# A change to a kernel

A Trainium2 kernel in raw Bass. Each change is traced through the code before it is run; then its result is given, and at the end why.

## The inputs

From the reference program:

~~~python
kernel_name = 'mk_early_fusion_embed_d1_tok_img768_r4_8785c7'
~~~

The reference program's inputs, by name, type and shape:

~~~text
x: float32 [64, 3, 224, 224]
x_txt: int32 [64, 77]
L0_tok_W: float32 [192, 768]
L0_tok_b: float32 [192]
L0_tok_class_token: float32 [192]
L0_tok_pos_emb: float32 [197, 192]
L0_txt_emb: float32 [8000, 192]
L0_txt_Wq: float32 [64, 192]
L0_txt_bq: float32 [192]
L0_txt_Wk: float32 [64, 192]
L0_txt_bk: float32 [192]
L0_txt_Wv: float32 [64, 192]
L0_txt_bv: float32 [192]
L0_txt_Wf: float32 [192, 192]
L0_txt_bf: float32 [192]
L0_txt_g1: float32 [192]
L0_txt_b1: float32 [192]
L0_txt_g2: float32 [192]
L0_txt_b2: float32 [192]
L0_attn_Wq: float32 [192, 256]
L0_attn_Wk: float32 [192, 256]
L0_attn_Wv: float32 [192, 256]
L0_attn_Wo: float32 [256, 192]
L0_attn_Wg: float32 [192, 192]
L0_ffn_ln_w: float32 [192]
L0_ffn_w_router: float32 [192, 16]
L0_ffn_wi: float32 [16, 192, 768]
L0_ffn_wo: float32 [16, 768, 192]
~~~

## The kernel

This version passes the check below. Parts that the changes do not touch are left out, as marked.

~~~python
from contextlib import ExitStack
import numpy as np
import concourse.bass as bass
from concourse import mybir
F32 = mybir.dt.float32
I32 = mybir.dt.int32
BF16 = mybir.dt.bfloat16
ALU = mybir.AluOpType
ACT = mybir.ActivationFunctionType
AX = mybir.AxisListType
ds = bass.ds
BATCH = 64
TXT = 77
IMG = 196
SEQ = 1 + IMG + TXT
D = 192
D0, D1 = 128, 64
VOCAB = 8000
PATCH = 768
KP = PATCH // 128
TH = 12
# ... lines 22 to 30 stand in the diff
LN_EPS = 1e-5
C_OFF = (0, 99, 197)
C_LEN = (99, 98, 77)
CH = 99
NC_ = 3
PADT = C_OFF[2] + CH
KD = D // 96
AH, AD = 4, 64
DIM = AH * AD
AT0, AT1, AT2 = 0, SEQ, SEQ + (SEQ - C_OFF[1])
ATW = AT2 + C_LEN[2]
EXP = 16
# ... lines 43 to 51 left out
class Chain:
    def __init__(self, engine, sem):
        self.engine, self.sem, self.base, self.n = engine, sem, 0, 0
    def step(self, instruction):
        instruction.then_inc(self.sem, 1)
        self.n += 1
    def settle(self):
        self.engine.wait_ge(self.sem, self.base + self.n)
    def enter(self, offset):
        self.outer, self.base, self.n = (self.base + self.n, self.base + self.n + offset, 0)
# ... lines 62 to 64 left out
        self.base, self.n = self.start + per_turn * turns, 0
class Scope:
    def __init__(self, nc, ctx, prefix):
        self.nc, self.ctx, self.prefix = nc, ctx, prefix
    def sb(self, name, shape, dt=F32):
        return self.ctx.enter_context(self.nc.sbuf_tensor(f"{self.prefix}_{name}", shape, dt))
    def ps(self, name, shape, dt=F32):
        return self.ctx.enter_context(self.nc.psum_tensor(f"{self.prefix}_{name}", shape, dt))
    def sem(self, name):
        return self.ctx.enter_context(self.nc.semaphore(f"{self.prefix}_{name}"))
def text_phase(nc, io, txt, ident, sems):
    with ExitStack() as ctx:
        S = Scope(nc, ctx, "t")
        S.sem = lambda name: sems.sem(f"t_{name}")
        h = S.sb("h", [128, 2, BATCH * TXT])
        ids = S.sb("ids", [TXT, BATCH], I32)
# ... lines 81 to 104 stand in the diff
        rstd = S.sb("rstd", [128, 2])
        minus_half = S.sb("minus_half", [128, 2])
        shift = S.sb("shift", [128, 2])
        aff1 = S.sb("aff1", [128, 2, 2])
        aff2 = S.sb("aff2", [128, 2, 2])
        tb = S.sb("tb", [128, 2, 2, FCOL])
# ... lines 111 to 141 stand in the diff
            sp.dma_start(pos[:], io["pos"]).then_inc(loaded, 16)
            sp.dma_start(wqk[:], io["wqk"]).then_inc(loaded, 16)
            sp.dma_start(wv[:], io["wv"]).then_inc(loaded, 16)
# ... lines 145 to 228 stand in the diff
                        q = 2 * j + par
                        act.wait_ge(u_ready, layer * FSTEPS + q + 1)
                        act.activation(tb[:, par, 0, :], h[:, 0, ds(q * FCOL, FCOL)], ACT.Identity,
                                       scale=aff1[:, 0, 0:1], bias=aff1[:, 1, 0:1])
                        act.activation(tb[0:D1, par, 1, :], h[0:D1, 1, ds(q * FCOL, FCOL)], ACT.Identity,
                                       scale=aff1[0:D1, 0, 1:2], bias=aff1[0:D1, 1, 1:2]).then_inc(t_ready, 1)
            act.wait_ge(aff2_ready, LAYERS + 1)
            with act.Fori(0, BATCH // 2) as j:
                for par in range(2):
                    b = 2 * j + par
                    act.wait_ge(y_stored, b + 1)
                    act.activation(tb[:, par, 0, 0:TXT], h[:, 0, cols(b)], ACT.Identity,
                                   scale=aff2[:, 0, 0:1], bias=aff2[:, 1, 0:1])
                    act.activation(tb[0:D1, par, 1, 0:TXT], h[0:D1, 1, cols(b)], ACT.Identity,
                                   scale=aff2[0:D1, 0, 1:2], bias=aff2[0:D1, 1, 1:2]).then_inc(y_ready, 1)
# ... lines 244 to 319 stand in the diff
                        lo, hi = tb[:, par, 0, :], tb[0:D1, par, 1, :]
                        pe.matmul(ps_s[:, par, 0:FCOL], wf[:, 0, 0:D0], lo, start=True, stop=False)
                        pe.matmul(ps_s[:, par, 0:FCOL], wf[0:D1, 1, 0:D0], hi, start=False, stop=True)
                        pe.matmul(ps_s[0:D1, 2 + par, 0:FCOL], wf[:, 0, D0:D], lo, start=True, stop=False)
                        pe.matmul(ps_s[0:D1, 2 + par, 0:FCOL], wf[0:D1, 1, D0:D], hi, start=False, stop=True).then_inc(f_ready, 1)
            with pe.Fori(0, BATCH // 2) as j:
                for par in range(2):
                    pe.wait_ge(y_ready, 2 * j + par + 1)
                    pe.transpose(ps_s[0:TXT, par, 0:D0], tb[:, par, 0, 0:TXT], ident[:])
                    pe.transpose(ps_s[0:TXT, par, D0:D], tb[0:D1, par, 1, 0:TXT], ident[0:D1, 0:D1]).then_inc(y_turned, 1)
        @block.vector
# ... lines 331 to 337 stand in the diff
            ch.step(dve.tensor_scalar(ids_low[:], ids[:], 0.0, float(VOCAB), ALU.is_lt, ALU.mult))
            ch.settle()
            ch.step(dve.tensor_tensor(ids_wrapped[:], ids[:], ids_low[:], ALU.add))
            ch.settle()
            dve.tensor_scalar(ids_ok[:], ids_wrapped[:], 0.0, float(VOCAB - 1), ALU.max, ALU.min).then_inc(ids_ready, 1)
            dve.memset(aff2[:, 0, :], 1.0)
            ch.step(dve.memset(aff2[:, 1, :], 0.0))
            ch.step(dve.memset(mv[:], 1.0))
            ch.settle()
# ... lines 347 to 393 stand in the diff
                ch.settle()
                dve.tensor_scalar(var_eps[:], mv[:, :, 1], BN_EPS, None, ALU.add).then_inc(var_ready, 1)
                dve.wait_ge(rstd_ready, n)
                ch.step(dve.tensor_tensor(aff[:, 0, :], vecs[:, which, :], rstd[:], ALU.mult))
                ch.settle()
# ... lines 399 to 424 stand in the diff
                with dve.Fori(0, FSTEPS // 2) as j:
                    for par in range(2):
                        q = 2 * j + par
                        ch.base, ch.n = base + done + q, 0
                        dve.wait_ge(f_ready, layer * FSTEPS + q + 1)
                        dve.scalar_tensor_tensor(out=h[:, 0, ds(q * FCOL, FCOL)], in0=ps_s[:, par, 0:FCOL], scalar=vecs[:, 0, 0:1],
                                                 in1=tb[:, par, 0, :], op0=ALU.add, op1=ALU.add)
                        ch.step(dve.scalar_tensor_tensor(out=h[0:D1, 1, ds(q * FCOL, FCOL)], in0=ps_s[0:D1, 2 + par, 0:FCOL],
                                                         scalar=vecs[0:D1, 0, 1:2], in1=tb[0:D1, par, 1, :], op0=ALU.add, op1=ALU.add))
                        ch.settle()
                        dve.bn_stats(out=stats[:, 0, ds(q, 1), :], in_=h[:, 0, ds(q * FCOL, FCOL)])
                        dve.bn_stats(out=stats[0:D1, 1, ds(q, 1), :], in_=h[0:D1, 1, ds(q * FCOL, FCOL)]).then_inc(u_ready, 1)
                ch.base, ch.n = base, done + FSTEPS
                dve.wait_ge(u_ready, (layer + 1) * FSTEPS + 2)
                dve.sem_inc(passed_dve, 1)
# ... lines 440 to 442 left out
            with dve.Fori(0, BATCH // 2) as j:
                for par in range(2):
                    b = 2 * j + par
                    dve.wait_ge(y_turned, b + 1)
                    dve.tensor_copy(txt[:, ds(b, 1), :], ps_s[0:TXT, par, 0:D]).then_inc(y_stored, 1)
def carry(engine, sem):
    engine.sem_inc(sem, 1)
def fusion_phase(nc, io, out, txt, ident, rows_dram, table_dram, run, sems):
    with ExitStack() as ctx:
        S = Scope(nc, ctx, "f")
        S.sem = lambda name: sems.sem(f"f_{name}")
# ... lines 454 to 456 left out
        bias = S.sb("bias", [CH, 2, D])
        wq = S.sb("wq", [96, KD, DIM])
        wk = S.sb("wk", [96, KD, DIM])
        wv = S.sb("wv", [96, KD, DIM])
# ... lines 461 to 466 left out
        ones = S.sb("ones", [CH, CH], BF16)
        rank = S.sb("rank", [CH, NC_, EXP])
        minus_half = S.sb("minus_half", [CH, NC_])
# ... lines 470 to 494 left out
        eq, less, ex = (S.sb(n, [CH, NC_, EXP]) for n in ("eq", "less", "ex"))
        esum = S.sb("esum", [CH, NC_])
        ranked = S.sb("ranked", [CH, NC_, EXP])
        first = S.sb("first", [CH, NC_])
# ... lines 499 to 505 left out
        loaded, made, filled = S.sem("loaded"), S.sem("made"), S.sem("filled")
        xk_in = [S.sem("xk_in0"), S.sem("xk_in1")]
        rows_out = [S.sem("rows_out0"), S.sem("rows_out1")]
        slots_out = [S.sem("slots_out0"), S.sem("slots_out1")]
        (tok_done, h_ready, text_ready, var1, rstd1, ln1, xT_turned, xT_lo, xT_hi, qk_done, qk_read, fm,
         vg_done, vg_ready, at_done, masked, num_done, o_ready, oT_turned, oT_ready, oT_high, y_done, h2_ready,
         var2, rstd2, rms_ready, l_ready, normed, base_ready, nT_turned, nT_ready, lg_done, ex_in, ex_ready,
         rp_ready, hot_ready, cum_done, slots_ready, ob_ready, pool_chain, chain, passed_dve, passed_pool) = (S.sem(n) for n in (
# ... lines 514 to 518 left out
        LOADS = 12
        MADE = 13
        def turns(engine, turn):
            for i in range(4):
                turn(i, i, i >= 0, i >= 1, i >= 2, i >= 3)
            with engine.Fori(0, BATCH // 4 - 1) as j:
                for k in range(4):
                    turn(4 * j + 4 + k, k, True, True, True, True)
            for i in range(BATCH, BATCH + 3):
                turn(i, i % 4, False, i - 1 < BATCH, i - 2 < BATCH, True)
        passed_sp = S.sem("passed_sp")
# ... lines 530 to 532 left out
        def _(sp):
            sp.dma_start(wt[:], io["w_tok"]).then_inc(loaded, 16)
            sp.dma_start(posb[:], io["pos_emb"]).then_inc(loaded, 16)
            sp.dma_start(bias[:], io["tok_bias"]).then_inc(loaded, 16)
            for t, n in ((wq, "a_wq"), (wk, "a_wk"), (wv, "a_wv"), (wg, "a_wg")):
                sp.dma_start(t[:], io[n].rearrange("(k p) n -> p k n", p=96)).then_inc(loaded, 16)
            sp.dma_start(wo[:], io["a_wo"].rearrange("(k p) n -> p k n", p=128)).then_inc(loaded, 16)
            sp.dma_start(wr[:], io["w_router"].rearrange("(k p) n -> p k n", p=96)).then_inc(loaded, 16)
            sp.dma_start(lnw[:], io["ln_w"].partition_broadcast(CH)).then_inc(loaded, 16)
            sp.dma_start(mask[:], io["mask"]).then_inc(loaded, 16)
            sp.dma_start(rank[:], io["rank"]).then_inc(loaded, 16)
            sp.wait_ge(made, MADE)
            sp.dma_start(table_dram.rearrange("(p n) o -> p (n o)", p=128), pad_ids[:]).then_inc(filled, 16)
            def load_patches(b, p2):
                sp.wait_ge(tok_done, b + 1)
                carry(sp, passed_sp)
                sp.dma_start(xk[:, p2, :, :].rearrange("p k t -> p (k t)"),
                             io["patches"][ds(b, 1), :, :].rearrange("b p n -> (b p) n")).then_inc(xk_in[p2], 16)
            def store_rows(b, q):
                sp.wait_ge(ob_ready, b + 1)
                carry(sp, passed_sp)
                for n in range(NC_):
                    rows = slice(0, C_LEN[n])
                    sp.dma_start(rows_v[ds(b, 1), C_OFF[n]:C_OFF[n] + C_LEN[n], :].rearrange("b t n -> (b t) n"),
                                 rt[rows, q, n, :]).then_inc(rows_out[q], 16)
                    sp.dma_start(out[ds(b, 1), C_OFF[n]:C_OFF[n] + C_LEN[n], :].rearrange("b t n -> (b t) n"),
                                 ob[rows, q, n, :]).then_inc(rows_out[q], 16)
# ... lines 560 to 573 left out
        def _(pool):
# ... lines 575 to 580 left out
            pool.memset(minus_half[:], -0.5).then_inc(made, 1)
            pool.memset(ones[:], 1.0).then_inc(made, 1)
            pool.iota(tid[:], [[CH, NC_]], base=0, channel_multiplier=1, allow_small_or_imprecise_dtypes=True).then_inc(made, 1)
            pool.wait_ge(made, MADE)
            pool.wait_ge(loaded, 16 * LOADS)
            pool.wait_ge(filled, 16)
            ch = Chain(pool, pool_chain)
            def turn(i, p4, a, b1, b2, c):
                p2 = p4 % 2
                if a:
                    if not isinstance(i, int) or i >= 4:
                        pool.wait_ge(l_ready, i - 3)
                    pool.tensor_copy(h[0:TXT, p4, 2, :], txt[:, ds(i, 1), :].rearrange("p b n -> p (b n)")).then_inc(text_ready, 1)
                if c:
                    pool.wait_ge(var2, i - 2)
                    pool.tensor_tensor(rs2[:], ve2[:], minus_half[:], ALU.pow).then_inc(rstd2, 1)
                    pool.wait_ge(rstd2, i - 2)
                    ch.step(pool.tensor_tensor(ms1[:], mv2[:, :, 1], rs2[:], ALU.mult))
                    ch.settle()
                    ch.step(pool.tensor_tensor(ms2[:], ms1[:], rs2[:], ALU.mult))
                    ch.settle()
                    carry(pool, passed_pool)
                    ch.step(pool.tensor_scalar(ms3[:], ms2[:], 1e-6, None, ALU.add))
                    ch.settle()
                    pool.tensor_tensor(rms[:], ms3[:], minus_half[:], ALU.pow).then_inc(rms_ready, 1)
                if a:
                    pool.wait_ge(var1, i + 1)
                    pool.tensor_tensor(rs1[:], ve1[:], minus_half[:], ALU.pow).then_inc(rstd1, 1)
                if c:
                    q = 1 - p2
                    pool.wait_ge(normed, i - 2)
                    pool.tensor_tensor(rt[:, q, :, D:2 * D], h[:, (p4 + 1) % 4, :, :], ln2[:], ALU.add).then_inc(base_ready, 1)
                    pool.wait_ge(rp_ready, i - 2)
                    carry(pool, passed_pool)
                    for n in range(NC_):
                        mm = pool.tensor_scalar(ob[:, q, n, :], rt[:, q, n, 0:D], rt[:, q, n, 2 * D:2 * D + 1], None, ALU.mult)
                    ch.step(mm)
                    ch.settle()
                    pool.tensor_tensor(ob[:, q, :, :], ob[:, q, :, :], rt[:, q, :, D:2 * D], ALU.add).then_inc(ob_ready, 1)
                    pool.wait_ge(slots_ready, i - 1)
                    carry(pool, passed_pool)
                    for n in range(NC_):
                        rows = slice(0, C_LEN[n])
                        pool.indirect_dma_start(
                            out=table_dram, out_offset=bass.IndirectOffsetOnAxis(ap=slot[rows, q, n:n + 1], axis=0),
                            in_=tid_i[rows, q, n:n + 1], in_offset=None,
                            bounds_check=EXP * REGION - 1, oob_is_err=False).then_inc(slots_out[q], 16)
# ... lines 628 to 630 left out
            done = ch.n
# ... lines 632 to 642 left out
        def _(act):
            act.wait_ge(made, MADE)
            def turn(i, p4, a, b1, b2, c):
                p2 = p4 % 2
                if b1:
                    q = 1 - p2
                    for n in range(4):
                        act.wait_ge(qk_done, 4 * (i - 1) + n + 1)
                        act.wait_ge(fm, 4 * (i - 1) + n + 1)
                        act.activation(e_sb[:, n, :], B[3 + n][:, 0:SEQ], ACT.Exp)
                        act.activation(r_sb[:, n, :], B[3 + n][:, 0:SEQ], ACT.Relu).then_inc(qk_read, 1)
                if c:
                    act.wait_ge(nT_turned, i - 2)
                    act.activation(nT[:, 0, 0:SEQ], B[1][0:96, 0:SEQ], ACT.Copy)
                    act.activation(nT[:, 1, 0:SEQ], B[2][0:96, 0:SEQ], ACT.Copy).then_inc(nT_ready, 1)
                if b1:
                    act.wait_ge(vg_done, 4 * (i - 1) + 1)
                    act.activation(va[:, q, 0:2, :, 0:AD], B[3][0:CH, :].rearrange("p (c h e) -> p c h e", c=2, h=AH), ACT.Copy)
                    act.wait_ge(vg_done, 4 * (i - 1) + 2)
                    act.activation(va[:, q, 2, :, 0:AD], B[4][0:CH, 0:DIM].rearrange("p (h e) -> p h e", h=AH), ACT.Copy)
                    act.wait_ge(vg_done, 4 * (i - 1) + 3)
                    act.activation(th[:, q, 0:2, :], B[5][0:CH, 0:2 * D].rearrange("p (c n) -> p c n", c=2), ACT.Tanh, scale=0.5)
                    act.wait_ge(vg_done, 4 * (i - 1) + 4)
                    act.activation(th[:, q, 2, :], B[6][0:CH, 0:D], ACT.Tanh, scale=0.5).then_inc(vg_ready, 1)
                if c:
                    act.wait_ge(ex_in, i - 2)
                    act.activation(ex[:], less[:], ACT.Exp).then_inc(ex_ready, 1)
                if a:
                    act.wait_ge(xT_turned, i + 1)
                    act.activation(xT[:, p2, 0, 0:SEQ], B[1][0:96, 0:SEQ], ACT.Copy).then_inc(xT_lo, 1)
                if b2:
                    act.wait_ge(oT_turned, i - 1)
                    act.activation(oT[:, 0, 0:SEQ], B[1][:, 0:SEQ], ACT.Copy).then_inc(oT_ready, 1)
            turns(act, turn)
        @block.tensor
        def _(pe):
# ... lines 679 to 689 left out
            def turned(source):
# ... lines 691 to 762 left out
            def turn(i, p4, a, b1, b2, c):
# ... lines 764 to 813 left out
        def _(dve):
# ... lines 815 to 828 left out
            def turn(i, p4, a, b1, b2, c):
# ... lines 830 to 880 left out
                if b2:
                    for n in range(8):
                        hh, part = 2 * (n // 4) + n % 2, (n % 4) // 2
# ... lines 884 to 959 left out
            done = ch.n
# ... lines 961 to 969 left out
def moe_phase(nc, io, out, ident, rows_dram, table_dram, run, sems):
    with ExitStack() as ctx:
        S = Scope(nc, ctx, "m")
        S.sem = lambda name: sems.sem(f"m_{name}")
# ... lines 974 to 992 left out
        g = S.sb("rows", [TILE, N3, ROW])
# ... lines 994 to 1002 left out
        loaded, small, made, tiles_ready = S.sem("loaded"), S.sem("small"), S.sem("made"), S.sem("tiles_ready")
# ... lines 1004 to 1033 left out
        def _(pool):
# ... lines 1035 to 1037 left out
            def gather(t, j, p):
# ... lines 1039 to 1044 left out
                pool.indirect_dma_start(
                    out=g[:, p, :], out_offset=None, in_=rows_dram,
                    in_offset=bass.IndirectOffsetOnAxis(ap=ids_g[:, p:p + 1], axis=0),
# ... lines 1048 to 1075 left out
        def _(act):
# ... lines 1077 to 1083 left out
            def x_copy(t):
# ... lines 1085 to 1087 left out
                act.activation(xr[D1:128, 1, :], ps_x[0:D1, TILE:2 * TILE], ACT.Copy).then_inc(x_ready, 1)
            act.sem_inc(x_ready, 1)
# ... lines 1090 to 1100 left out
        def _(pe):
            pe.wait_ge(loaded, 48)
            pe.wait_ge(tiles_ready, 1)
            def turn_x(t, j, p):
# ... lines 1105 to 1107 left out
                pe.transpose(ps_x[0:D1, TILE:2 * TILE], g[:, p, D0:D], ident[:]).then_inc(x_turned, 1)
# ... lines 1109 to 1153 left out
        def _(dve):
            ch = Chain(dve, chain)
            dve.sem_inc(y_ready, 3)
# ... lines 1157 to 1188 left out
            dve.sem_inc(tiles_ready, 1)
# ... lines 1190 to 1195 left out
            def finish(t, j, p):
# ... lines 1197 to 1199 left out
                dve.scalar_tensor_tensor(out=ob[:, p, :], in0=ps_y[:, 0:D], scalar=g[:, p, 2 * D:2 * D + 1], in1=g[:, p, D:2 * D],
                                         op0=ALU.mult, op1=ALU.add).then_inc(y_ready, 1)
# ... lines 1202 to 1220 left out
def build(nc, io, out):
    with ExitStack() as ctx:
        S = Scope(nc, ctx, "g")
        rows_dram = nc.dram_tensor("token_rows", [BATCH * SEQ, ROW], F32, kind="Internal").ap()
        table_dram = nc.dram_tensor("expert_table", [TABLE, 1], I32, kind="Internal").ap()
        ident = S.sb("ident", [128, 128])
        run = S.sb("run", [CH, EXP])
        made = S.sem("made")
        with nc.Block() as block:
            @block.gpsimd
            def _(pool):
                pool.memset(ident[:], 0.0).then_inc(made, 1)
# ... lines 1233 to 1241 left out
def layout(inputs):
# ... lines 1243 to 1246 left out
    r["emb"] = a["L0_txt_emb"]
    p, i = np.meshgrid(np.arange(TXT), np.arange(D // 2))
    pe = np.zeros((TXT, D), f)
    pe[:, ::2] = np.sin(p / 2500 ** (2 * i / D)).T
    pe[:, 1::2] = np.cos(p / 2500 ** (2 * i / D)).T
    pos = np.zeros((128, 2, TXT), f)
    pos[:, 0] = pe.T[0:D0]
    pos[0:D1, 1] = pe.T[D0:D]
    r["pos"] = pos
    wqk = np.zeros((SLICE + 1, 2, 3, 4, 32), f)
    for s, n in enumerate("qk"):
# ... lines 1258 to 1275 stand in the diff
    patches[:, :, :, 1:1 + IMG] = x.transpose(0, 2, 1, 3)
    r["patches"] = patches.reshape(BATCH, 128, KP * 2 * CH)
    r["w_tok"] = a["L0_tok_W"].T.reshape(KP, 128, D).transpose(1, 0, 2)
    pe = np.zeros((2 * CH, D), f)
    pe[0:1 + IMG] = a["L0_tok_pos_emb"]
    r["pos_emb"] = pe.reshape(2, CH, D).transpose(1, 0, 2)
    tb = np.zeros((2 * CH, D), f)
    tb[0] = a["L0_tok_class_token"]
    tb[1:1 + IMG] = a["L0_tok_b"]
    r["tok_bias"] = tb.reshape(2, CH, D).transpose(1, 0, 2)
    for n in ("Wq", "Wk", "Wv", "Wo", "Wg"):
# ... lines 1287 to 1299 left out
def kernel(**inputs):
# ... lines 1301 to 1304 left out
    io = {k: nc.dram_tensor(f"in_{k}", v.shape, mybir.dt.from_np(v.dtype), kind="ExternalInput").ap()
# ... lines 1306 to 1310 left out
~~~

## The check

Each version is built for the chip and then run in the instruction-level simulator with its race detector on. The run must end, and the outputs must be finite and agree with the reference within bounds. A version can fail by a data race, a semaphore race, a deadlock, NaN or inf, wrong values, a read of memory that it has not written, or a refusal by the build. The simulator fills memory that was never written with NaN and refuses most reads of bytes that still belong to an earlier tile.

## Change 1, to the kernel above

~~~diff
--- before.py
+++ after.py
@@ -22,9 +22,8 @@
 HD = D // TH
 SLICE = D // 3
 LAYERS = 2
-HS = TH * TXT
-HHALF = HS // 2
-VA = TH * (HD + 1)
+HHALF = TH * TXT // 2
+GATHERS = 4
 FCOL = 4 * TXT
 FSTEPS = BATCH // 4
 BN_EPS = 1e-5
@@ -81,24 +80,22 @@
         ids_low = S.sb("ids_low", [TXT, BATCH])
         ids_wrapped = S.sb("ids_wrapped", [TXT, BATCH])
         ids_ok = S.sb("ids_ok", [TXT, BATCH], I32)
-        ids_now = S.sb("ids_now", [TXT, 2], I32)
-        rows = S.sb("rows", [TXT, 2, D])
+        ids_now = S.sb("ids_now", [TXT, 2, GATHERS], I32)
+        rows = S.sb("rows", [TXT, 2, GATHERS, D])
         pos = S.sb("pos", [128, 2, TXT])
         wqk = S.sb("wqk", [SLICE + 1, 2, 3, 128])
-        wv = S.sb("wv", [SLICE + 1, VA])
+        wv = S.sb("wv", [SLICE + 1, D])
         wf = S.sb("wf", [128, 2, D])
         vecs = S.sb("vecs", [128, 5, 2])
-        hs = S.sb("hs", [SLICE + 1, 3, TXT])
-        q_sb = S.sb("q", [128, 2, 3, TXT])
-        k_sb = S.sb("k", [128, 2, 3, TXT])
-        v_sb = S.sb("v", [TXT, 2, VA])
+        hs = S.sb("hs", [SLICE + 1, 2, 3, 2 * TXT])
+        q_sb = S.sb("q", [128, 2, 3, 2 * TXT])
+        k_sb = S.sb("k", [128, 2, 3, 2 * TXT])
+        v_sb = S.sb("v", [TXT, 4, 2 * D])
         top = S.sb("top", [TXT, 4, 3])
-        less = S.sb("less", [TXT, 4, 3, TXT])
-        probs = S.sb("probs", [TXT, 4, 3, TXT])
+        rsum = S.sb("rsum", [TXT, 2, 4, 3])
+        rinv = S.sb("rinv", [TXT, 2, 4, 3])
+        probs = S.sb("probs", [TXT, 2, 4, 3, TXT])
         pt = S.sb("pt", [TXT, TH, TXT])
-        rsum = S.sb("rsum", [TXT, TH])
-        o_sb = S.sb("o", [TXT, TH, HD])
-        ot = S.sb("ot", [128, 2, TXT])
         stats = S.sb("stats", [128, 2, BATCH, 6])
         mv = S.sb("mv", [128, 2, 2])
         var_eps = S.sb("var_eps", [128, 2])
@@ -111,31 +108,40 @@
         ps_s = S.ps("scores", [128, 4, 512])
         ps_pt = S.ps("probsT", [128, 2, 512])
         ps_qk = S.ps("qk", [128, 512])
-        ps_vo = S.ps("vo", [128, 512])
-        q_ps = ps_qk[:, 0:3 * TXT]
-        k_ps = ps_qk[:, 3 * TXT:6 * TXT]
-        v_ps = ps_vo[0:TXT, 0:VA]
-        o_ps = ps_vo[0:TXT, 256:256 + VA].rearrange("p (h e) -> p h e", h=TH)
-        ot_ps = ps_pt[:, 0, 0:2 * TXT].rearrange("p (c t) -> p c t", c=2)
+        ps_o = S.ps("mixed", [128, 512])
+        v_ps = ps_s[0:TXT, 3, 3 * TXT:3 * TXT + D]
+        o_ps = ps_o[:, 0:2 * TXT].rearrange("p (c t) -> p c t", c=2)
         loaded, const_ready = S.sem("loaded"), S.sem("const_ready")
         ids_ready, ids_copied = S.sem("ids_ready"), S.sem("ids_copied")
         gathered = [S.sem("gathered0"), S.sem("gathered1")]
-        rows_turned, embedded = S.sem("rows_turned"), S.sem("embedded")
+        rows_turned, embedded, v_cleared = S.sem("rows_turned"), S.sem("embedded"), S.sem("v_cleared")
         aff1_ready, aff2_ready = S.sem("aff1_ready"), S.sem("aff2_ready")
         var_ready, rstd_ready = S.sem("var_ready"), S.sem("rstd_ready")
-        staged, qk_projected, v_projected = S.sem("staged"), S.sem("qk_projected"), S.sem("v_projected")
-        qk_ready, v_ready = S.sem("qk_ready"), S.sem("v_ready")
-        scored, shifted, probs_ready = S.sem("scored"), S.sem("shifted"), S.sem("probs_ready")
-        turned, pt_low, pt_high = S.sem("turned"), S.sem("pt_low"), S.sem("pt_high")
-        mixed, normed, o_turned = S.sem("mixed"), S.sem("normed"), S.sem("o_turned")
-        ot_ready, z_ready = S.sem("ot_ready"), S.sem("z_ready")
+        base_low, base_high = S.sem("base_low"), S.sem("base_high")
+        staged, projected, projection_read = S.sem("staged"), S.sem("projected"), S.sem("projection_read")
+        v_projected, v_read = S.sem("v_projected"), S.sem("v_read")
+        inverted = S.sem("inverted")
+        scored, topped, exp_done, normed = S.sem("scored"), S.sem("topped"), S.sem("exp_done"), S.sem("normed")
+        turned, pt_ready, mixed, added, z_ready = (S.sem("turned"), S.sem("pt_ready"), S.sem("mixed"), S.sem("added"),
+                                                   S.sem("z_ready"))
         t_ready, f_ready, u_ready = S.sem("t_ready"), S.sem("f_ready"), S.sem("u_ready")
         y_ready, y_turned, y_stored = S.sem("y_ready"), S.sem("y_turned"), S.sem("y_stored")
         dve_chain, passed_dve, passed_pool = S.sem("dve_chain"), S.sem("passed_dve"), S.sem("passed_pool")
         def cols(b):
             return ds(b * TXT, TXT)
+        def turns(engine, n0, pair0, turn):
+            for b in range(4):
+                turn(n0 + b, b, pair0 + b // 2, b)
+            with engine.Fori(0, BATCH // 4 - 2) as j:
+                for k in range(4):
+                    turn(n0 + 4 * j + 4 + k, 4 * j + 4 + k, pair0 + 2 * j + 2 + k // 2, k)
+            for b in range(BATCH - 4, BATCH):
+                turn(n0 + b, b, pair0 + b // 2, b % 4)
+        def within(b, ahead):
+            return not isinstance(b, int) or b + ahead < BATCH
+        PAIRS = BATCH // 2
         block = ctx.enter_context(nc.Block())
-        LOADS = 8
+        LOADS = 9
         @block.sync
         def _(sp):
             sp.dma_start(ids[:], io["ids"]).then_inc(loaded, 16)
@@ -145,84 +151,86 @@
             sp.dma_start(wf[:, 0, :], io["Wf"][0:D0, :]).then_inc(loaded, 16)
             sp.dma_start(wf[0:D1, 1, :], io["Wf"][D0:D, :]).then_inc(loaded, 16)
             sp.dma_start(vecs[:], io["vecs"]).then_inc(loaded, 16)
-            sp.dma_start(hs[SLICE:SLICE + 1, :, :], io["ones"]).then_inc(loaded, 16)
+            for par in range(2):
+                sp.dma_start(hs[SLICE:SLICE + 1, par, :, :], io["ones"]).then_inc(loaded, 16)
         @block.gpsimd
         def _(pool):
             pool.memset(minus_half[:], -0.5).then_inc(const_ready, 1)
             pool.wait_ge(const_ready, 1)
-            pool.wait_ge(ids_ready, 1)
-            with pool.Fori(0, BATCH // 2) as j:
+            with pool.Fori(0, BATCH // (2 * GATHERS)) as j:
                 for par in range(2):
-                    pool.wait_ge(rows_turned, 2 * j + par + 1)
-                    pool.tensor_copy(ids_now[:, par:par + 1], ids_ok[:, ds(2 * j + par, 1)]).then_inc(ids_copied, 1)
+                    b = 2 * GATHERS * j + par * GATHERS
+                    pool.wait_ge(rows_turned, b + GATHERS)
+                    pool.tensor_copy(ids_now[:, par, :], ids_ok[:, ds(b, GATHERS)]).then_inc(ids_copied, 1)
                     pool.wait_ge(ids_copied, 2 * j + par + 1)
                     pool.sem_inc(passed_pool, 1)
-                    pool.indirect_dma_start(
-                        out=rows[:, par, :], out_offset=None, in_=io["emb"],
-                        in_offset=bass.IndirectOffsetOnAxis(ap=ids_now[:, par:par + 1], axis=0),
-                    ).then_inc(gathered[par], 16)
-            for n in range(2 * LAYERS):
-                pool.wait_ge(var_ready, n + 1)
-                pool.tensor_tensor(rstd[:], var_eps[:], minus_half[:], ALU.pow).then_inc(rstd_ready, 1)
+                    for g in range(GATHERS):
+                        pool.indirect_dma_start(
+                            out=rows[:, par, g, :], out_offset=None, in_=io["emb"],
+                            in_offset=bass.IndirectOffsetOnAxis(ap=ids_now[:, par, g:g + 1], axis=0),
+                        ).then_inc(gathered[par], 16)
+            def stage(pair, first_batch, par):
+                c = ds(first_batch * TXT, 2 * TXT)
+                pool.tensor_copy(hs[0:SLICE, par, 0, :], h[0:SLICE, 0, c])
+                pool.tensor_copy(hs[0:SLICE, par, 1, :], h[SLICE:D0, 0, c])
+                pool.tensor_copy(hs[0:SLICE, par, 2, :], h[0:D1, 1, c]).then_inc(staged, 1)
+            def turn(n, b, pair, p4):
+                if p4 % 2 and within(b, 4):
+                    pool.wait_ge(v_projected, n + 1)
+                    stage(pair + 2, b + 3, p4 // 2)
+                for r in range(4):
+                    pool.wait_ge(inverted, 4 * n + r + 1)
+                    pool.tensor_tensor(probs[:, p4 % 2, r, :, :], probs[:, p4 % 2, r, :, :],
+                                       rinv[:, p4 % 2, r, :].unsqueeze(2).to_broadcast([TXT, 3, TXT]),
+                                       ALU.mult).then_inc(normed, 1)
+            with pool.Fori(0, LAYERS) as layer:
+                pool.wait_ge(base_low, layer + 1)
+                pool.wait_ge(base_high, layer + 1)
+                stage(layer * PAIRS, 0, 0)
+                stage(layer * PAIRS + 1, 2, 1)
+                turns(pool, layer * BATCH, layer * PAIRS, turn)
+                for k in range(2):
+                    pool.wait_ge(var_ready, 2 * layer + k + 1)
+                    pool.tensor_tensor(rstd[:], var_eps[:], minus_half[:], ALU.pow).then_inc(rstd_ready, 1)
         @block.scalar
         def _(act):
             act.wait_ge(loaded, 16 * LOADS)
-            def stage(n, b, layer):
-                act.activation(hs[0:SLICE, 0, :], h[0:SLICE, 0, cols(b)], ACT.Identity,
-                               scale=aff2[0:SLICE, 0, 0:1], bias=aff2[0:SLICE, 1, 0:1])
-                act.activation(hs[0:SLICE, 1, :], h[SLICE:D0, 0, cols(b)], ACT.Identity,
-                               scale=aff2[SLICE:D0, 0, 0:1], bias=aff2[SLICE:D0, 1, 0:1])
-                act.activation(hs[0:SLICE, 2, :], h[0:D1, 1, cols(b)], ACT.Identity,
-                               scale=aff2[0:D1, 0, 1:2], bias=aff2[0:D1, 1, 1:2]).then_inc(staged, 1)
-            def qk_relu(n, par):
-                act.wait_ge(qk_projected, n + 1)
-                act.activation(q_sb[:, par, :, :], q_ps.rearrange("p (c t) -> p c t", c=3), ACT.Relu)
-                act.activation(k_sb[:, par, :, :], k_ps.rearrange("p (c t) -> p c t", c=3), ACT.Relu).then_inc(qk_ready, 1)
+            def turn(n, b, pair, p4):
+                par = p4 % 2
+                for r in range(4):
+                    act.wait_ge(topped, 4 * n + r + 1)
+                    for c in range(3):
+                        e = act.activation(probs[:, par, r, c, :], ps_s[0:TXT, r, c * TXT:(c + 1) * TXT], ACT.Exp,
+                                           bias=top[:, r, c:c + 1], accum_out=rsum[:, par, r, c:c + 1])
+                    e.then_inc(exp_done, 1)
+                if within(b, 1):
+                    v_relu(n + 1, (p4 + 1) % 4)
+                if within(b, 2):
+                    (k_relu if par else q_relu)(pair + 1, (p4 // 2 + 1) % 2)
+            def q_relu(pair, par):
+                act.wait_ge(projected, 2 * pair + 1)
+                act.activation(q_sb[:, par, :, :], ps_qk[:, 0:6 * TXT].rearrange("p (c t) -> p c t", c=3), ACT.Relu,
+                               scale=float(D) ** -0.5).then_inc(projection_read, 1)
+            def k_relu(pair, par):
+                act.wait_ge(projected, 2 * pair + 2)
+                act.activation(k_sb[:, par, :, :], ps_qk[:, 0:6 * TXT].rearrange("p (c t) -> p c t", c=3),
+                               ACT.Relu).then_inc(projection_read, 1)
             def v_relu(n, par):
                 act.wait_ge(v_projected, n + 1)
-                act.activation(v_sb[:, par, :], v_ps, ACT.Relu).then_inc(v_ready, 1)
-            def pt_copy(n):
-                act.wait_ge(turned, n + 1)
-                act.activation(pt[:, 0:TH // 2, :], ps_pt[0:TXT, 0, 0:HHALF].rearrange("p (h t) -> p h t", h=TH // 2),
-                               ACT.Copy).then_inc(pt_low, 1)
-            def exps(n):
-                act.wait_ge(shifted, n + 1)
-                act.activation(probs[:], less[:], ACT.Exp, scale=float(D) ** -0.5).then_inc(probs_ready, 1)
-            def ot_add(n):
-                act.wait_ge(o_turned, n + 1)
-                act.wait_ge(z_ready, n + 1)
-                act.activation(ot[:, 0, :], ot_ps[:, 0, :], ACT.Identity, bias=aff2[:, 1, 0:1])
-                act.activation(ot[0:D1, 1, :], ot_ps[0:D1, 1, :], ACT.Identity, bias=aff2[0:D1, 1, 1:2]).then_inc(ot_ready, 1)
-            def turn(n, b, par, first=False, stage_next=True, project_next=True):
-                if not first:
-                    pt_copy(n - 1)
-                if project_next:
-                    qk_relu(n + 1, 1 - par)
-                exps(n)
-                if not first:
-                    ot_add(n - 1)
-                if project_next:
-                    v_relu(n + 1, 1 - par)
-                if stage_next:
-                    stage(n + 2, b + 2, None)
-            act.sem_inc(ot_ready, 1)
+                v4 = v_ps.rearrange("p (g two d) -> p g two d", two=2, d=HD)
+                to = v_sb[:, par, :].rearrange("p (g w) -> p g w", w=4 * HD)
+                act.activation(to[:, :, 0:HD], v4[:, :, 0, :], ACT.Relu)
+                act.activation(to[:, :, 3 * HD:4 * HD], v4[:, :, 1, :], ACT.Relu).then_inc(v_read, 1)
+            act.wait_ge(v_cleared, 1)
             with act.Fori(0, LAYERS) as layer:
-                n0 = layer * BATCH
+                n0, pair0 = layer * BATCH, layer * PAIRS
                 act.wait_ge(aff2_ready, layer + 1)
-                stage(n0, 0, layer)
-                qk_relu(n0, 0)
+                act.activation(h[:, 0, :], h[:, 0, :], ACT.Identity, scale=aff2[:, 0, 0:1],
+                               bias=aff2[:, 1, 0:1]).then_inc(base_low, 1)
+                q_relu(pair0, 0)
+                k_relu(pair0, 0)
                 v_relu(n0, 0)
-                stage(n0 + 1, 1, layer)
-                turn(n0, 0, 0, first=True)
-                with act.Fori(0, BATCH // 2 - 2) as j:
-                    for k in range(2):
-                        b = 2 * j + 1 + k
-                        turn(n0 + b, b, (1 + k) % 2)
-                turn(n0 + BATCH - 3, BATCH - 3, 1)
-                turn(n0 + BATCH - 2, BATCH - 2, 0, stage_next=False)
-                turn(n0 + BATCH - 1, BATCH - 1, 1, stage_next=False, project_next=False)
-                pt_copy(n0 + BATCH - 1)
-                ot_add(n0 + BATCH - 1)
+                turns(act, n0, pair0, turn)
                 act.wait_ge(aff1_ready, layer + 1)
                 with act.Fori(0, FSTEPS // 2) as j:
                     for par in range(2):
@@ -244,76 +252,73 @@
         @block.tensor
         def _(pe):
             pe.wait_ge(loaded, 16 * LOADS)
-            pe.sem_inc(rows_turned, 2)
-            with pe.Fori(0, BATCH // 2) as j:
+            pe.sem_inc(rows_turned, 2 * GATHERS)
+            with pe.Fori(0, BATCH // (2 * GATHERS)) as j:
                 for par in range(2):
-                    pe.wait_ge(gathered[par], 16 * j + 16)
-                    pe.wait_ge(embedded, 2 * j + par + 1)
-                    pe.transpose(ps_s[:, par, 0:TXT], rows[:, par, 0:D0], ident[0:TXT, 0:TXT])
-                    pe.transpose(ps_s[0:D1, par, TXT:2 * TXT], rows[:, par, D0:D], ident[0:TXT, 0:TXT]).then_inc(rows_turned, 1)
-            def project_qk(n):
-                pe.wait_ge(staged, n + 1)
-                for s, out in ((0, q_ps), (1, k_ps)):
+                    pe.wait_ge(gathered[par], GATHERS * (16 * j + 16))
+                    for g in range(GATHERS):
+                        pe.wait_ge(embedded, 2 * GATHERS * j + par * GATHERS + g + 1)
+                        pe.transpose(ps_s[:, g % 2, 0:TXT], rows[:, par, g, 0:D0], ident[0:TXT, 0:TXT])
+                        pe.transpose(ps_s[0:D1, g % 2, TXT:2 * TXT], rows[:, par, g, D0:D], ident[0:TXT, 0:TXT]).then_inc(rows_turned, 1)
+            def project(pair, par, which):
+                pe.wait_ge(staged, pair + 1)
+                for c in range(3):
+                    mm = pe.matmul(ps_qk[:, 2 * c * TXT:2 * (c + 1) * TXT], wqk[:, which, c, :], hs[:, par, which, :],
+                                   start=True, stop=True)
+                mm.then_inc(projected, 1)
+            def project_v(par, k):
+                pe.matmul(v_ps, hs[:, par, 2, k * TXT:(k + 1) * TXT], wv[:], start=True, stop=True).then_inc(v_projected, 1)
+            def scores(n, p4, r):
+                g, t = slice(32 * r, 32 * r + 32), slice((p4 % 2) * TXT, (p4 % 2 + 1) * TXT)
+                for c in range(3):
+                    mm = pe.matmul(ps_s[0:TXT, r, c * TXT:(c + 1) * TXT], q_sb[g, p4 // 2, c, t], k_sb[g, p4 // 2, c, t],
+                                   start=True, stop=True)
+                mm.then_inc(scored, 1)
+            def turn_probs(n, p4):
+                for r in range(4):
+                    pe.wait_ge(normed, 4 * n + r + 1)
                     for c in range(3):
-                        mm = pe.matmul(out[:, c * TXT:(c + 1) * TXT], wqk[:, s, c, :], hs[:, s, :], start=True, stop=True)
-                mm.then_inc(qk_projected, 1)
-            def project_v():
-                pe.matmul(v_ps, hs[:, 2, :], wv[:], start=True, stop=True).then_inc(v_projected, 1)
-            def scores(n, par):
-                pe.wait_ge(qk_ready, n + 1)
-                for c in range(3):
-                    for r in range(4):
-                        g = slice(32 * r, 32 * r + 32)
-                        mm = pe.matmul(ps_s[0:TXT, r, c * TXT:(c + 1) * TXT],
-                                       q_sb[g, par, c, :], k_sb[g, par, c, :], start=True, stop=True)
-                mm.then_inc(scored, 1)
-            def turn_probs(n):
-                pe.wait_ge(probs_ready, n + 1)
-                pe.wait_ge(ot_ready, n + 1)
-                for hh in range(TH):
-                    a, c = divmod(hh, 6)
-                    mm = pe.transpose(ps_pt[0:TXT, a, c * TXT:(c + 1) * TXT], probs[:, hh % 4, hh // 4, :], ident[0:TXT, 0:TXT])
-                mm.then_inc(turned, 1)
-            def mix(n, par, v_next):
-                pe.wait_ge(pt_low, n + 1)
-                pe.wait_ge(pt_high, n + 1)
-                pe.wait_ge(v_ready, n + 1 + v_next)
-                for hh in range(TH):
-                    mm = pe.matmul(o_ps[:, hh, :], pt[:, hh, :], v_sb[:, par, hh * (HD + 1):(hh + 1) * (HD + 1)],
-                                   start=True, stop=True)
+                        hh = 3 * (r % 2) + c
+                        mm = pe.transpose(ps_pt[0:TXT, r // 2, hh * TXT:(hh + 1) * TXT], probs[:, p4 % 2, r, c, :], ident[0:TXT, 0:TXT])
+                    if r % 2:
+                        mm.then_inc(turned, 1)
+            def mix(n, p4):
+                pe.wait_ge(added, n + 1)
+                for half in range(2):
+                    pe.wait_ge(pt_ready, 2 * n + half + 1)
+                    for c in range(3):
+                        g = 2 * c + half
+                        for k in range(2):
+                            mm = pe.matmul(o_ps[32 * (g % 4):32 * (g % 4) + 32, g // 4, :],
+                                           v_sb[:, p4, 32 * (2 * g + k):32 * (2 * g + k) + 32],
+                                           pt[:, 6 * half + 3 * k + c, :], start=(k == 0), stop=(k == 1))
                 mm.then_inc(mixed, 1)
-            def turn_out(n):
-                pe.wait_ge(normed, n + 1)
-                o = o_sb[:].rearrange("p h e -> p (h e)")
-                pe.transpose(ot_ps[:, 0, :], o[:, 0:D0], ident[0:TXT, 0:TXT])
-                pe.transpose(ot_ps[0:D1, 1, :], o[:, D0:D], ident[0:TXT, 0:TXT]).then_inc(o_turned, 1)
-            def turn(n, par, first=False, project_next=True):
-                if not first:
-                    turn_probs(n - 1)
-                scores(n, par)
-                if project_next:
-                    project_qk(n + 1)
-                if first:
-                    pe.wait_ge(v_ready, n + 1)
-                else:
-                    mix(n - 1, 1 - par, 1)
-                    turn_out(n - 1)
-                if project_next:
-                    project_v()
+            def turn(n, b, pair, p4):
+                pe.wait_ge(projection_read, 2 * pair + 2)
+                for r in range(3):
+                    pe.wait_ge(exp_done, 4 * n + r + 1)
+                    scores(n, p4, r)
+                pe.wait_ge(exp_done, 4 * n + 4)
+                pe.wait_ge(v_read, n + 1)
+                if within(b, 1):
+                    project_v(((p4 + 1) // 2) % 2, (p4 + 1) % 2)
+                scores(n, p4, 3)
+                if p4 or not isinstance(b, int) or b:
+                    turn_probs(n - 1, (p4 + 3) % 4)
+                if within(b, 2):
+                    pe.wait_ge(projection_read, 2 * pair + 2 + p4 % 2)
+                    project(pair + 1, (p4 // 2 + 1) % 2, p4 % 2)
+                if p4 or not isinstance(b, int) or b:
+                    mix(n - 1, (p4 + 3) % 4)
             with pe.Fori(0, LAYERS) as layer:
-                n0 = layer * BATCH
-                project_qk(n0)
-                project_v()
-                turn(n0, 0, first=True)
-                with pe.Fori(0, BATCH // 2 - 2) as j:
-                    for k in range(2):
-                        turn(n0 + 2 * j + 1 + k, (1 + k) % 2)
-                turn(n0 + BATCH - 3, 1)
-                turn(n0 + BATCH - 2, 0)
-                turn(n0 + BATCH - 1, 1, project_next=False)
-                turn_probs(n0 + BATCH - 1)
-                mix(n0 + BATCH - 1, 1, 0)
-                turn_out(n0 + BATCH - 1)
+                n0, pair0 = layer * BATCH, layer * PAIRS
+                project(pair0, 0, 0)
+                pe.wait_ge(projection_read, 2 * pair0 + 1)
+                project(pair0, 0, 1)
+                project_v(0, 0)
+                turns(pe, n0, pair0, turn)
+                turn_probs(n0 + BATCH - 1, 3)
+                mix(n0 + BATCH - 1, 3)
                 with pe.Fori(0, FSTEPS // 2) as j:
                     for par in range(2):
                         pe.wait_ge(t_ready, layer * FSTEPS + 2 * j + par + 1)
@@ -331,7 +336,9 @@
         def _(dve):
             ch = Chain(dve, dve_chain)
             dve.sem_inc(embedded, 2)
-            dve.sem_inc(z_ready, 1)
+            dve.sem_inc(added, 1)
+            dve.sem_inc(exp_done, 4)
+            dve.memset(v_sb[:], 0.0).then_inc(v_cleared, 1)
             dve.sem_inc(u_ready, 2)
             dve.sem_inc(y_stored, 2)
             dve.wait_ge(loaded, 16 * LOADS)
@@ -347,47 +354,40 @@
             with dve.Fori(0, BATCH // 2) as j:
                 for par in range(2):
                     b = 2 * j + par
-                    dve.wait_ge(rows_turned, b + 3)
+                    dve.wait_ge(rows_turned, b + 2 * GATHERS + 1)
                     dve.scalar_tensor_tensor(out=h[:, 0, cols(b)], in0=ps_s[:, par, 0:TXT], scalar=2.0,
                                              in1=pos[:, 0, :], op0=ALU.mult, op1=ALU.add)
                     dve.scalar_tensor_tensor(out=h[0:D1, 1, cols(b)], in0=ps_s[0:D1, par, TXT:2 * TXT], scalar=2.0,
                                              in1=pos[0:D1, 1, :], op0=ALU.mult, op1=ALU.add).then_inc(embedded, 1)
             dve.wait_ge(embedded, BATCH + 2)
             dve.sem_inc(aff2_ready, 1)
-            def soften(n, par, first=False):
-                dve.wait_ge(scored, n + 1)
-                s = ps_s[0:TXT, :, 0:3 * TXT].rearrange("p r (c t) -> p r c t", c=3)
-                ch.step(dve.tensor_reduce(out=top[:], in_=s, axis=AX.X, op=ALU.max))
-                ch.settle()
-                if not first:
-                    dve.wait_ge(probs_ready, n)
-                dve.tensor_tensor(less[:], s, top[:].unsqueeze(3).to_broadcast([TXT, 4, 3, TXT]),
-                                  ALU.subtract).then_inc(shifted, 1)
-            def pt_copy(n):
-                dve.wait_ge(turned, n + 1)
-                dve.tensor_copy(pt[:, TH // 2:TH, :], ps_pt[0:TXT, 1, 0:HHALF].rearrange("p (h t) -> p h t", h=TH // 2)).then_inc(pt_high, 1)
-            def norm(n):
+            def turn(n, b, pair, p4):
+                for r in range(4):
+                    dve.wait_ge(scored, 4 * n + r + 1)
+                    dve.tensor_reduce(out=top[:, r, :], in_=ps_s[0:TXT, r, 0:3 * TXT].rearrange("p (c t) -> p c t", c=3),
+                                      axis=AX.X, op=ALU.max, negate=True).then_inc(topped, 1)
+                invert(n, p4 % 2, 0)
+                if p4 or not isinstance(b, int) or b:
+                    copy_probs(n - 1)
+                invert(n, p4 % 2, 2)
+                if p4 or not isinstance(b, int) or b:
+                    add_mixed(n - 1, b - 1)
+            def invert(n, par, first):
+                for r in range(first, first + 2):
+                    dve.wait_ge(exp_done, 4 * n + r + 5)
+                    dve.reciprocal(rinv[:, par, r, :], rsum[:, par, r, :]).then_inc(inverted, 1)
+            def copy_probs(n):
+                for half in range(2):
+                    dve.wait_ge(turned, 2 * n + half + 1)
+                    dve.tensor_copy(pt[:, 6 * half:6 * half + 6, :],
+                                    ps_pt[0:TXT, half, 0:HHALF].rearrange("p (h t) -> p h t", h=TH // 2)).then_inc(pt_ready, 1)
+            def add_mixed(n, b):
                 dve.wait_ge(mixed, n + 1)
-                ch.step(dve.reciprocal(rsum[:], o_ps[:, :, HD]))
-                ch.settle()
-                dve.tensor_tensor(o_sb[:], o_ps[:, :, 0:HD], rsum[:].unsqueeze(2).to_broadcast([TXT, TH, HD]),
-                                  ALU.mult).then_inc(normed, 1)
-            def residual(n, b):
-                dve.wait_ge(ot_ready, n + 2)
-                dve.scalar_tensor_tensor(out=h[:, 0, cols(b)], in0=h[:, 0, cols(b)], scalar=aff2[:, 0, 0:1],
-                                         in1=ot[:, 0, :], op0=ALU.mult, op1=ALU.add)
-                ch.step(dve.scalar_tensor_tensor(out=h[0:D1, 1, cols(b)], in0=h[0:D1, 1, cols(b)], scalar=aff2[0:D1, 0, 1:2],
-                                                 in1=ot[0:D1, 1, :], op0=ALU.mult, op1=ALU.add))
-                ch.settle()
+                dve.tensor_tensor(h[:, 0, cols(b)], h[:, 0, cols(b)], o_ps[:, 0, :], ALU.add)
+                dve.tensor_tensor(h[0:D1, 1, cols(b)], h[0:D1, 1, cols(b)], o_ps[0:D1, 1, :], ALU.add).then_inc(added, 1)
+                dve.wait_ge(added, n + 2)
                 dve.bn_stats(out=stats[:, 0, ds(b, 1), :], in_=h[:, 0, cols(b)])
                 dve.bn_stats(out=stats[0:D1, 1, ds(b, 1), :], in_=h[0:D1, 1, cols(b)]).then_inc(z_ready, 1)
-            def turn(n, b, par, first=False):
-                if not first:
-                    pt_copy(n - 1)
-                soften(n, par, first)
-                if not first:
-                    norm(n - 1)
-                    residual(n - 1, b - 1)
             def affine(aff, count, which, n, ready):
                 dve.bn_aggr(out=mv[:, 0, :], in_=stats[:, 0, 0:count, :].rearrange("p n s -> p (n s)"))
                 ch.step(dve.bn_aggr(out=mv[0:D1, 1, :], in_=stats[0:D1, 1, 0:count, :].rearrange("p n s -> p (n s)")))
@@ -399,26 +399,18 @@
                 ch.step(dve.tensor_tensor(shift[:], mv[:, :, 0], aff[:, 0, :], ALU.mult))
                 ch.settle()
                 dve.tensor_tensor(aff[:, 1, :], vecs[:, which + 1, :], shift[:], ALU.subtract).then_inc(ready, 1)
-            TURN_CHAIN, LAYER_CHAIN = 3, 3 * (BATCH + 0) + FSTEPS + 6
+            LAYER_CHAIN = FSTEPS + 6
             with dve.Fori(0, LAYERS) as layer:
                 ch.enter(layer * LAYER_CHAIN)
                 start, base = ch.start, ch.base
                 n0 = layer * BATCH
-                turn(n0, 0, 0, first=True)
-                done = ch.n
-                with dve.Fori(0, BATCH // 2 - 2) as j:
-                    for k in range(2):
-                        ch.base, ch.n = base + done + (2 * j + k) * TURN_CHAIN, 0
-                        b = 2 * j + 1 + k
-                        turn(n0 + b, b, (1 + k) % 2)
-                        assert ch.n == TURN_CHAIN
-                ch.base, ch.n = base, done + (BATCH - 4) * TURN_CHAIN
-                for b in range(BATCH - 3, BATCH):
-                    turn(n0 + b, b, b % 2)
-                pt_copy(n0 + BATCH - 1)
-                norm(n0 + BATCH - 1)
-                residual(n0 + BATCH - 1, BATCH - 1)
-                dve.wait_ge(z_ready, n0 + BATCH + 1)
+                dve.wait_ge(aff2_ready, layer + 1)
+                dve.tensor_scalar(h[0:D1, 1, :], h[0:D1, 1, :], aff2[0:D1, 0, 1:2], aff2[0:D1, 1, 1:2],
+                                  ALU.mult, ALU.add).then_inc(base_high, 1)
+                turns(dve, n0, layer * PAIRS, turn)
+                copy_probs(n0 + BATCH - 1)
+                add_mixed(n0 + BATCH - 1, BATCH - 1)
+                dve.wait_ge(z_ready, n0 + BATCH)
                 dve.sem_inc(passed_dve, 1)
                 affine(aff1, BATCH, 1, 2 * layer + 1, aff1_ready)
                 done = ch.n
@@ -1258,18 +1250,14 @@
         wqk[0:SLICE, s, :, :, 0:HD] = a[f"L0_txt_W{n}"].reshape(SLICE, 3, 4, HD)
         wqk[SLICE, s, :, :, 0:HD] = a[f"L0_txt_b{n}"].reshape(3, 4, HD)
     r["wqk"] = wqk.reshape(SLICE + 1, 2, 3, 128)
-    wv = np.zeros((SLICE + 1, TH, HD + 1), f)
-    wv[0:SLICE, :, 0:HD] = a["L0_txt_Wv"].reshape(SLICE, TH, HD)
-    wv[SLICE, :, 0:HD] = a["L0_txt_bv"].reshape(TH, HD)
-    wv[SLICE, :, HD] = 1.0
-    r["wv"] = wv.reshape(SLICE + 1, VA)
+    r["wv"] = np.concatenate([a["L0_txt_Wv"], a["L0_txt_bv"][None]], axis=0)
     r["Wf"] = a["L0_txt_Wf"]
     vecs = np.zeros((128, 5, 2), f)
     for n, name in enumerate(("bf", "g1", "b1", "g2", "b2")):
         vecs[:, n, 0] = a[f"L0_txt_{name}"][0:D0]
         vecs[0:D1, n, 1] = a[f"L0_txt_{name}"][D0:D]
     r["vecs"] = vecs
-    r["ones"] = np.ones((1, 3, TXT), f)
+    r["ones"] = np.ones((1, 3, 2 * TXT), f)
     G, P = 14, 16
     x = a["x"].reshape(BATCH, 3, G, P, G, P).transpose(0, 1, 3, 5, 2, 4).reshape(BATCH, KP, 128, IMG)
     patches = np.zeros((BATCH, 128, KP, 2 * CH), f)
~~~

### Trace

1. The hunks in order.
 - Constants: HS and VA go, GATHERS = 4 arrives.
 - Buffers: ids_now and rows gain a group of four. hs, q_sb and k_sb become pair-wide. v_sb becomes [77,4,384]. rsum becomes [77,2,4,3]; rinv and a double-buffered probs arrive; less, o_sb and ot go.
 - PSUM: v_ps moves into bank 3 of ps_s, and o_ps gets its own tensor.
 - Semaphores: a new list, a `turns` helper, and LOADS 8 to 9.
 - SP: two loads of ones.
 - Pool: grouped gather, `stage`, normalisation of probs, rstd inside the layer loop; `pool.wait_ge(ids_ready, 1)` is deleted.
 - Scalar: exps with bias and accum_out, the relus, the in-place affine of h.
 - Tensor: grouped row transposes, new project/scores/mix.
 - Vector: seeds, v_sb memset, reduce/invert/copy/add.
 - Layout: wv loses its ones column, ones widens.

2. Loads. ids, pos, wqk, wv, wf low, wf high and vecs make seven; the loop over `par` adds two. That is nine, so `16 * LOADS` = 144 is met. The ones input is (1,3,154), matching `hs[64:65, par, :, :]`. Agreed.

3. PSUM sizes. ps_qk uses 6*77 = 462 columns of 512. v_ps covers 231 to 423 of bank 3. o_ps uses 154. Banks in all: 4+2+1+1 = 8, which fits the eight of the PSUM.

4. Gather ring. PE seeds `rows_turned` with 8. Group m (b = 4m) waits for b+4. The slot was last used by group m-2, whose four transposes bring the count to 8+4(m-2)+4 = 4m+4, so it matches. For m=0 the wait is 4, m=1 is 8, both met by the seed alone; m=15 waits 64 = 8+56. DVE waits b+9, the seed plus b+1. PE waits `embedded` b+1 with seed 2: bank b%2 is free after b-2. `gathered[par]` reaches 64 per group, and PE waits 4*(16j+16). Counts hold.

5. Who orders the source of that copy? The new first trip is:
 `pool.wait_ge(rows_turned, b + GATHERS)` and `pool.tensor_copy(ids_now[:, par, :], ids_ok[:, ds(b, GATHERS)])`.
 ids_ok is written by DVE alone: `dve.tensor_scalar(ids_ok[:], ids_wrapped[:], ...).then_inc(ids_ready, 1)`. The only wait on `ids_ready` was the deleted one. Could another wait carry the order?
 - `const_ready` is incremented by Pool's own memset.
 - `rows_turned` >= 4 is met by `pe.sem_inc(rows_turned, 2 * GATHERS)`, which PE performs after `pe.wait_ge(loaded, 144)` only. PE waits on nothing from DVE before that.
 So neither trip par=0 nor par=1 of j=0 has an edge from the DVE write. Only from j=1 on are the trips ordered, by way of later `embedded` increments: the wait of 12 needs real transposes, and even those depend on `embedded`, which has a DVE seed of 2 issued before the ids work.

6. Timing of that pair. After `loaded` reaches 144, DVE still has tensor_scalar, settle, tensor_tensor, settle, tensor_scalar. Pool needs only PE's semaphore increment, then copies ids_ok[:, 0:4]. The read therefore comes before the write, on bytes never written; DVE's later write of ids_ok overlaps a read nothing orders with it. The Trainium skill states that engines are independent and that unsynchronised access to the same memory is a hazard. The copy is int32 to int32, so no float NaN is produced at that point. The stale indices then feed the indirect DMA, whose first byte comes about 1 µs later, after the DVE write.

7. Bank 3 sharing. PE turn n waits `exp_done` 4n+4 (seed 4, so exp(n-1,3)) and `v_read` n+1, then writes v_ps for n+1 and scores(n,3). Scalar reads v_ps(n+1) after its exps of turn n, hence after topped(n,3), hence after scores(n,3) and the DVE reduce of bank 3. The next write of bank 3 waits `v_read` n+2. No collision.

8. top and rsum. scored(n+1,r) needs exp_done 4(n+1)+r+1, which is exp(n,r), so top[:, r] is free. rsum[par] is rewritten at n+2 after topped(n+2,r), issued on DVE behind the reciprocal of n. probs[par] at n+2 is likewise behind turn_probs(n) on PE.

9. Head mapping. pt index 6*half+3k+c holds r = 2*half+k, head 4c+r = 2(2c+half)+k = 2g+k. v_sb columns 32(2g+k) hold v of head 2g in the low 16, and head 2g+1 in the high 16 of the second block, zeros elsewhere from the memset guarded by `v_cleared`. The k=0, k=1 pair into one 32-partition quadrant is adjacent, so a later start clears only finished groups. o_ps for g=5 is partitions 32 to 63, column block 1: correct.

10. hs reuse. Pool at odd p4 waits `v_projected` n+1 and stages pair+2 from b+3; for b=1 that is batch 4, and for b=59 it is batch 62, while b=61 is excluded. Its q and k projections came earlier on PE. `projection_read` before pair+1 q is 2*pair+2, before k 2*pair+3; both are supplied by Scalar's preceding relu.

11. Progress. PE turn n needs normed(n-1), which comes from inverted(n-1), issued in DVE turn n-1, before DVE waits on anything of PE turn n+1. `added` seed 1 against wait n+1 means add(n-1). Last turn: mix(63) follows turn_probs(63). No cycle appears.

12. Weighing. The counts, banks and head layout close. The removed `ids_ready` wait leaves ids_ok written by DVE and read by Pool with nothing between, in the first two trips on every schedule. The forecast is a data race on ids_ok. An unwritten-read report at the Pool copy is the second possibility, since the race is likely to be met with the read first; bad gather indices would come only after it.

Verdict before the run: it fails with a data race (chance of passing: 4 in 100).

### Result

The version read memory that it had not written, or went out of bounds.

~~~text
RuntimeError: Attempt to read data for sbuf tensor t_ids_ok (id: 13) accessed memory that's uninitialized
~~~

## Trying a fix

Step 5 found this fault: `t_ids_ok` is the buffer that Pool's first `tensor_copy` reads with no edge from DVE's write, and step 6 gave the early read reported. A repair must restore the `ids_ready` wait before Pool's gather loop, covering every trip once.

~~~diff
--- before.py
+++ after.py
@@ -158,4 +158,5 @@
             pool.memset(minus_half[:], -0.5).then_inc(const_ready, 1)
             pool.wait_ge(const_ready, 1)
+            pool.wait_ge(ids_ready, 1)
             with pool.Fori(0, BATCH // (2 * GATHERS)) as j:
                 for par in range(2):
~~~

DVE increments `ids_ready` with the instruction that writes all of `ids_ok`, so one wait before the loop orders every later copy on Pool. DVE reaches that increment after the loads and its own chain alone, with no printed wait on Pool, so no cycle should arise. The remaining risk is a fault that the early stop hid in the new attention pipeline; its counts, bank sharing and head layout appear consistent. Chance of passing: 88 in 100.

The patched version failed with a data race.

~~~text
RaceCondition: Serialization hazard (Pool instruction with Q7 core 0 reading SBUF partitions 64-79 then Pool instruction with Q7 core 4 reading SBUF partitions 64-79): the earlier instruction is Pool instruction #93 and engine Pool is only synchronized with Pool instructions through #91 when the current instruction issues; two Q7 cores both reading, or both writing, the same 16 SBUF partitions at the same time can corrupt data and hang the Pool engine (seen on trn2 hardware). Make the Pool engine wait for the earlier instruction's completion before it issues the current one.
Earlier instruction:
I-159 :  PL TensorCopy out=[dt.float32@t_hs_set+616:[[924, 64], [1, 154]]] in=[dt.float32@t_h_set+630938:[[9856, 64], [1, 154]]] 
Current instruction:
[cut]
~~~

### A second try, on top of the first

The run shows the first fault gone and another that it hid. Pool #93, `I-159`, is the second copy in `stage`: it reads `h[SLICE:D0, 0, c]`. Cores count from the operand's start partition, so core 0 reads 64-79. The current instruction is cut; it is likely the first multiply on 77 rows of `probs`, whose core 4 reads 64 upward. Its `inverted` wait reaches back through the first staged pair, likely #91, not the second. Change 1 set this off by moving staging to Pool. The reverse order has the same slip: before a later `stage`, `v_projected` at n+1 does not follow turn n-1's multiplies. A repair must supply both orders: `staged` at pair+1 after the copies and `normed` at 4n before them. That keeps staging on Pool.

~~~diff
--- before.py
+++ after.py
@@ -176,7 +176,9 @@
                 pool.tensor_copy(hs[0:SLICE, par, 1, :], h[SLICE:D0, 0, c])
                 pool.tensor_copy(hs[0:SLICE, par, 2, :], h[0:D1, 1, c]).then_inc(staged, 1)
+                pool.wait_ge(staged, pair + 1)
             def turn(n, b, pair, p4):
                 if p4 % 2 and within(b, 4):
                     pool.wait_ge(v_projected, n + 1)
+                    pool.wait_ge(normed, 4 * n)
                     stage(pair + 2, b + 3, p4 // 2)
                 for r in range(4):
~~~

Each layer stages 2 + 2 + 28 = 32 pairs, so `staged` reaches pair+1 exactly when that pair's copies end. `normed` stands at 4n once earlier turns finish. Both waits name Pool's own earlier work, so they add no cycle. Copies from partition 64 then overlap no 77-row multiply, and the `rstd` steps follow through `var_ready`. A fault later in the pipeline could still be hidden, since the run stopped in the first turns. Chance of passing: 85 in 100.

The patched version passed the check.

The runs confirm both faults in turn, and the full check then passes; the patched version was not run on a chip. It cures both. Neither wait around `stage` was tested alone. `staged` also holds Pool for the third copy, and between the two opening stages it adds order that this hazard does not need. Given up is the overlap of staging with the multiplies on Pool; the grouped gather and staging on Pool stay.

## Why change 1 failed

The first rule is the checker's: a copy such as Pool's `tensor_copy` here may not read bytes never written, and the simulator stops before the later DVE write could form a race. Before the change, `pool.wait_ge(ids_ready, 1)` protected every gather trip. On a chip the first gathers could take leftover bytes as row indices; what it would return is not run.

The second rule is also the checker's, and its hazard is real on trn2: two Q7 cores may not both read, or both write, the same 16 partitions at one time. The Trainium skill, in "GPSIMD Engine Reference", adds that consecutive Pool instructions are no barrier between cores. Before the change, Scalar did this staging, so the copies from partition 64 used no Q7 core, and `probs` was not multiplied on Pool. Now both share one engine, and program order on it does not keep the cores apart. A wait that follows the earlier instruction's completion does, directly or through other engines.

The trace in hindsight. Steps 5 and 6 reached the first cause. Step 12 and the verdict ranked the outcomes wrongly: they forecast a data race and put the unwritten read second, although step 12 itself says "the race is likely to be met with the read first". If nothing has written the buffer by then, the check on unwritten bytes fires before a conflicting write exists. The stated check and the DVE chain of three operations after `loaded` showed this before the run.

Steps 10 to 12 never ask whether successive Pool instructions in `stage` and `turn` need waits between them. Step 10 orders `hs` against PE alone, and step 11 looks only for cycles. The second run showed that such waits are needed, and the patched version supplies them.

The counts of steps 2, 4 and 5 recount correctly: nine loads, 144, and waits of 4, 8 and 12 against a seed of 8.

To carry over. When a change drops a wait for the sole writer of a buffer, see whether any remaining wait follows the write; a wait met by seeds issued without regard to that write does not. If the reader is a copy such as Pool's `tensor_copy` here and then arrives before the first write, forecast an unwritten read ahead of a race. When work moves to Pool, count the cores from each operand's start partition and ask which earlier Pool instructions, not yet known to be complete, read or write the same partitions with other cores.
